# A change to a kernel

A Trainium2 kernel in raw Bass. Each change is traced through the code before it is run; then its result is given, and at the end why.

## The inputs

The reference program's inputs, by name, type and shape:

~~~text
x: float32 [16, 64, 512]
ctx_4096: float32 [16, 64, 512]
fside_Bx32xSxS2_0: float32 [16, 32, 64, 64]
mask_1x1xSxS2_ff0: float32 [1, 1, 64, 64]
mask_BxSxS2_bk0: bool [16, 64, 64]
L0_attn_w_qkv: float32 [512, 6144]
L0_attn_w_o: float32 [4096, 512]
L0_xattn_Wq: float32 [512, 512]
L0_xattn_Wk: float32 [512, 128]
L0_xattn_Wv: float32 [512, 128]
L0_xattn_Wo: float32 [512, 512]
L0_ffn_W_up: float32 [512, 512]
L0_ffn_gate_w: float32 [4, 512]
L0_ffn_expert_bias: float32 [4]
L0_ffn_lora_A: float32 [4, 8, 512]
L0_ffn_lora_B: float32 [4, 512, 8]
L1_attn_eta: float32 [1]
L1_xattn_Wq: float32 [512, 4096]
L1_xattn_Wk: float32 [512, 512]
L1_xattn_Wv: float32 [512, 512]
L1_xattn_Wo: float32 [4096, 512]
L1_ffn_W_base: float32 [512, 512]
L1_ffn_b_base: float32 [512]
L1_ffn_W_router: float32 [8, 512]
L1_ffn_A: float32 [8, 16, 512]
L1_ffn_B: float32 [8, 512, 16]
L2_attn_wq: float32 [512, 512]
L2_attn_bq: float32 [512]
L2_attn_wk: float32 [512, 128]
L2_attn_bk: float32 [128]
L2_attn_wv: float32 [512, 128]
L2_attn_bv: float32 [128]
L2_xattn_q_proj_w: float32 [4096, 512]
L2_xattn_k_proj_w: float32 [1024, 512]
L2_xattn_v_proj_w: float32 [1024, 512]
L2_xattn_o_proj_w: float32 [512, 4096]
L2_xattn_q_norm_w: float32 [128]
L2_xattn_k_norm_w: float32 [128]
L2_ffn_Wq: float32 [64, 512]
L2_ffn_Wr: float32 [48, 64]
L2_ffn_aux_keys: float32 [128, 64]
L2_ffn_aux_values: float32 [128, 512]
L2_ffn_Wvd: float32 [32, 512]
L2_ffn_Wvu: float32 [512, 32]
L2_ffn_Wu1: float32 [128, 512]
L2_ffn_bu1: float32 [128]
L2_ffn_Wu2: float32 [1, 128]
L2_ffn_bu2: float32 [1]
L2_ffn_gate_w1: float32 []
L2_ffn_gate_bias: float32 []
L2_ffn_log_rel: float32 [128]
L3_attn_Wqkv: float32 [512, 544]
L3_attn_Wo: float32 [512, 512]
L3_xattn_Wq: float32 [512, 4096]
L3_xattn_Wk: float32 [512, 4096]
L3_xattn_Wv: float32 [512, 4096]
L3_xattn_Wo: float32 [4096, 512]
L3_ffn_W_org: float32 [512, 512]
L3_ffn_lora_down: float32 [8, 512, 64]
L3_ffn_lora_up: float32 [8, 64, 512]
L3_ffn_lora_keys: float32 [8, 128]
L3_ffn_Wq: float32 [128, 512]
~~~

## The kernel

This version passes the check below. Parts that the changes do not touch are left out, as marked.

~~~python
from contextlib import ExitStack
import math
import numpy as np
import concourse.bass as bass
from concourse import mybir
F32 = mybir.dt.float32
F32R = mybir.dt.float32r
U8 = mybir.dt.uint8
ALU = mybir.AluOpType
ACT = mybir.ActivationFunctionType
AX = mybir.AxisListType
P = 128
BATCH, SEQ, DIM = 16, 64, 512
TOKENS = BATCH * SEQ
CH = DIM // P
TILES = TOKENS // P
HEADS = 32
HD = 128
# ... lines 19 to 25 left out
KV = 8
NR = HEADS // KV
# ... lines 28 to 36 left out
        self.sem, self.begin = sem, begin
    def at(self, n):
        return self.begin + n
class Signals:
    def __init__(self, nc, ctx):
# ... lines 42 to 49 left out
        self.q_done = released("q_done")
        self.k_done = released("k_done")
        self.v_done = released("v_done")
# ... lines 53 to 57 left out
        self.staged = released("staged")
        self.kd_done = released("kd_done")
# ... lines 60 to 75 left out
        self.k_ready = plain("k_ready")
        self.v_ready = plain("v_ready")
# ... lines 78 to 86 left out
        self.rope_step = plain("rope_step")
# ... lines 88 to 128 left out
class Steps:
    def __init__(self, signal, before=0):
        self.of, self.before, self.n = signal, before, 0
    def count(self):
        self.n += 1
        return self.of.sem
    def so_far(self):
        return self.of.at(self.before + self.n)
# ... lines 137 to 158 left out
def norm_vector(nc, dve, g):
    n, steps = g.norm, Steps(g.sig.norm_step)
# ... lines 161 to 180 left out
        bank = g.bank[t % 2]
# ... lines 182 to 194 left out
def wide_attention(nc, g, name, last, w_qo, w_kv, kv_heads, keys, scale, bias=None, mask=None,
                   q_norm=None, k_norm=None, key_mask=None):
    sig, feat, x, bank = g.sig, g.feat, g.x, g.bank
    both, rms = keys == "both", q_norm is not None
# ... lines 199 to 204 left out
    with ExitStack() as ctx:
# ... lines 206 to 276 left out
        with nc.Block() as block:
            @block.sync
            def _(sp):
# ... lines 280 to 303 left out
                with sp.Fori(0, rounds - 1) as i:
                    for n in range(2):
                        sp.wait_ge(sig.o_split.sem, sig.o_split.at(2 * i + n + 1))
                        load_q(2 * i + n + 1)
                        if both and n == 0:
                            sp.wait_ge(sig.k_done.sem, sig.k_done.at(UNITS * i + UNITS))
                            sp.wait_ge(sig.v_done.sem, sig.v_done.at(UNITS * i + UNITS))
# ... lines 311 to 352 left out
            def _(pe):
                def group_in(i, slot):
                    pe.wait_ge(landed(slot).sem, landed(slot).at(per_group * (i + 1)))
                def project_q(i, n):
                    uu, slot, u = BODY * i + n, n // UNITS, n % UNITS
                    if u == 0 and per_group and not rms:
                        group_in(i, slot)
                    for j in range(2):
                        if u == 0:
                            pe.wait_ge(sig.q_split.sem, sig.q_split.at(4 * i + 2 * slot + j + 1))
                        pe.wait_ge(sig.q_done.sem, sig.q_done.at(2 * uu - 1 + j))
                        for hh in range(2):
                            h = 2 * j + hh
                            for c in range(CH):
                                at = (h * CH + c) * HD
                                for n_part, (wp, fp) in enumerate(parts):
                                    mm = nc.tensor.matmul(
                                        bank[j][:, hh * UT:(hh + 1) * UT].rearrange("p (b s) -> p b s", b=UB),
                                        wqo[:, wp, at:at + HD], own[:, fp, c, UB * u:UB * u + UB, :],
                                        start=(c == 0 and n_part == 0), stop=(c == CH - 1 and n_part == 2))
                        mm.then_inc(sig.q_ready.sem, 1)
                def project_k(i, n):
                    slot, u = (0 if both else n // UNITS), n % UNITS
                    kr = k_round(i, n)
                    if both and n == 0:
                        pe.wait_ge(sig.kv_in.sem, sig.kv_in.at(16 * (i + 1)))
                    if rms:
                        pe.wait_ge(sig.keys_taken.sem, sig.keys_taken.at(kr))
                    else:
                        pe.wait_ge(sig.k_done.sem, sig.k_done.at(kbanks * kr))
                    if both or kbanks == 2:
                        pe.wait_ge(sig.v_done.sem, sig.v_done.at(kbanks * kr))
                    if rms:
                        if u == 0:
                            group_in(i, slot)
                        for tt in range(2):
                            for c in range(CH):
                                mm = nc.tensor.matmul(
                                    bank[2][:, tt * HD:(tt + 1) * HD],
                                    feat[:, keys, c, UB * u + 2 * tt:UB * u + 2 * tt + 2, :],
                                    wkv[:, slot, c * HD:(c + 1) * HD], start=(c == 0), stop=(c == CH - 1))
                        mm.then_inc(sig.k_ready.sem, 1)
                        return
                    for h in range(kv_heads):
                        for c in range(CH):
                            w = wkv[:, slot, c * kdim + h * HD:c * kdim + (h + 1) * HD]
                            if both:
                                mm = nc.tensor.matmul(bank[2][:, :].rearrange("p (b k s) -> p b k s", k=2, s=SEQ), w,
                                                      feat[:, :, c, UB * u:UB * u + UB, :].rearrange(
                                                          "p k b s -> p b k s"),
                                                      start=(c == 0), stop=(c == CH - 1))
                            else:
                                out = bank[2 + h // 2][:, (h % 2) * UT:(h % 2 + 1) * UT]
                                mm = nc.tensor.matmul(out.rearrange("p (b s) -> p b s", b=UB), w,
                                                      feat[:, keys, c, UB * u:UB * u + UB, :],
                                                      start=(c == 0), stop=(c == CH - 1))
                        if h % 2 == 1 or kv_heads == 1:
                            mm.then_inc(sig.k_ready.sem, 1)
                def project_v(i, n):
                    slot, u = (0 if both else n // UNITS), n % UNITS
                    kr = k_round(i, n)
                    off = CH * kdim
                    if both or kbanks == 2:
                        pe.wait_ge(sig.k_done.sem, sig.k_done.at(kbanks * (kr + 1)))
                    else:
                        pe.wait_ge(sig.v_done.sem, sig.v_done.at(kr))
                    if both:
                        for b in range(UB):
                            for c in range(CH):
                                for k in (CTX, SELF):
                                    mm = nc.tensor.matmul(
                                        value_bank[k * SEQ:(k + 1) * SEQ, b * HD:(b + 1) * HD],
                                        feat[:, k, c, UB * u + b, :], wkv[:, slot, off + c * HD:off + (c + 1) * HD],
                                        start=(c == 0), stop=(c == CH - 1))
                        mm.then_inc(sig.v_ready.sem, 1)
                        return
                    for tt in range(2):
                        for c in range(CH):
                            out = bank[2 + tt][:, :] if kbanks == 2 else bank[3][:, tt * HD:(tt + 1) * HD]
                            mm = nc.tensor.matmul(
                                out, feat[:, keys, c, UB * u + 2 * tt:UB * u + 2 * tt + 2, :],
                                wkv[:, slot, off + c * kdim:off + (c + 1) * kdim],
                                start=(c == 0), stop=(c == CH - 1))
                        if kbanks == 2 or tt == 1:
                            mm.then_inc(sig.v_ready.sem, 1)
# ... lines 438 to 453 left out
                def scores(i, n):
                    uu, u = BODY * i + n, n % UNITS
                    pe.wait_ge(sig.q_done.sem, sig.q_done.at(2 * uu + 2))
# ... lines 457 to 476 left out
                def turn_probs(i, n):
                    uu = BODY * i + n
                    for half in range(halves):
                        pe.wait_ge(sig.p_ready.sem, sig.p_ready.at(halves * uu + half + 1))
                        pe.wait_ge(sig.pt_done.sem, sig.pt_done.at(halves * uu + half))
                        for blk in range(4):
                            mm = nc.tensor.transpose(bank[5][:, blk * P:(blk + 1) * P],
                                                     probs[:, half, blk * P:(blk + 1) * P], g.ident[:])
                        mm.then_inc(sig.pt_ready.sem, 1)
                def weighted_values(i, n):
                    uu, u, par = BODY * i + n, n % UNITS, n % 2
                    pe.wait_ge(sig.pt_done.sem, sig.pt_done.at(halves * (uu + 1)))
                    if n < UNITS or not both:
                        pe.wait_ge(sig.v_done.sem, sig.v_done.at(kbanks * (k_round(i, n) + 1)))
                    pe.wait_ge(sig.added.sem, sig.added.at(2 * uu))
                    for b2 in range(2):
                        for bp in range(2):
                            out = bank[6 + b2]
                            if both:
                                mm = nc.tensor.matmul(out[:, bp * UT:(bp + 1) * UT], v[:, u, 2 * bp + b2, :],
                                                      p_t[:, bp, b2 * UT:(b2 + 1) * UT], start=True, stop=True)
                                continue
                            rows = slice(b2 * SEQ, (b2 + 1) * SEQ)
                            if kv_heads == 1:
                                mm = nc.tensor.matmul(out[:, bp * UT:(bp + 1) * UT], v[rows, par, bp, :],
                                                      p_t[rows, 0, bp * UT:(bp + 1) * UT], start=True, stop=True)
                                continue
                            for h in range(GH):
                                mm = nc.tensor.matmul(
                                    out[:, bp * UT + h * SEQ:bp * UT + (h + 1) * SEQ],
                                    v[rows, par, bp, h * HD:(h + 1) * HD],
                                    p_t[rows, 0, bp * UT + h * SEQ:bp * UT + (h + 1) * SEQ], start=True, stop=True)
                        mm.then_inc(sig.o_ready.sem, 1)
# ... lines 510 to 523 left out
                def step(front, back):
                    new_keys = front and (front[1] < UNITS or not both)
                    if front and rms:
                        project_k(*front)
                    if front:
                        project_q(*front)
                    if new_keys and not rms:
                        project_k(*front)
                    if back:
                        turn_probs(*back)
                    if new_keys:
                        project_v(*front)
                    if back:
                        weighted_values(*back)
# ... lines 538 to 548 left out
            def _(act):
                def queries(i, n):
                    uu = BODY * i + n
                    for j in range(2):
                        act.wait_ge(sig.q_ready.sem, sig.q_ready.at(2 * uu + j + 1))
                        if rms:
# ... lines 555 to 557 left out
                            nc.scalar.mul(q_t[:, 2 * j:2 * j + 2, :].rearrange("p h s -> p (h s)"),
                                          bank[j][:, :], q_w[:, 0:1]).then_inc(sig.q_done.sem, 1)
                        else:
                            nc.scalar.copy(q_t[:, 2 * j:2 * j + 2, :].rearrange("p h s -> p (h s)"),
                                           bank[j][:, :]).then_inc(sig.q_done.sem, 1)
                def keys_out(i, n):
                    kr = k_round(i, n)
                    if rms:
                        act.wait_ge(sig.k_ready.sem, sig.k_ready.at(kr + 1))
# ... lines 567 to 572 left out
                    for j in range(kbanks):
                        act.wait_ge(sig.k_ready.sem, sig.k_ready.at(kbanks * kr + j + 1))
# ... lines 575 to 636 left out
            def _(dve):
                head_steps = Steps(sig.dve_step)
# ... lines 639 to 662 left out
                def values(i, n):
                    kr = k_round(i, n)
                    for j in range(kbanks):
                        dve.wait_ge(sig.v_ready.sem, sig.v_ready.at(kbanks * kr + j + 1))
# ... lines 667 to 672 left out
                        nc.vector.tensor_copy(dst, src).then_inc(sig.v_done.sem, 1)
# ... lines 674 to 688 left out
                def softmax(i, n):
                    uu = BODY * i + n
                    for half in range(halves):
                        steps = Steps(sig.dve_step, head + per_unit * uu + before_exp * half)
# ... lines 693 to 738 left out
                    for half in range(halves):
                        steps = Steps(sig.dve_step, head + per_unit * uu + before_exp * halves + after_exp * half)
# ... lines 741 to 790 left out
def narrow_attention(nc, g, name, last, weights, keys, scale, bias=None, rope=None, out_proj=True):
    sig, feat, x, bank = g.sig, g.feat, g.x, g.bank
    nbody = 2
    rounds = TILES // nbody
    blocks = KV // 2
    wk_at, wv_at, wo_at = CH * DIM, CH * (DIM + P), CH * (DIM + 2 * P)
    vcols = 2 * (ND + 1)
    with ExitStack() as ctx:
# ... lines 799 to 801 left out
        ks = sb("ks", [P, 2, CH, P])
        q_t = sb("q_t", [P, 2, NR, P])
# ... lines 804 to 814 left out
        attn = sb("attn", [P, HEADS, ND])
        attn_t = sb("attn_t", [P, NR, P])
        if bias is not None:
            bias_sb = sb("bias", [P, NR, 512])
        if rope is not None:
            consts = sb("consts", [P, rope.shape[1]])
            rot = consts[:, 0:P]
            cos, sin = consts[:, P:P + SEQ], consts[:, P + SEQ:P + 2 * SEQ]
            at = P + 2 * SEQ
            q_bias, k_bias, v_bias = consts[:, at:at + NR], consts[:, at + NR:at + NR + 1], \
                consts[:, at + NR + 1:at + NR + 1 + P]
            turned_q = sb("turned_q", [P, NR * P])
            turned_k = sb("turned_k", [P, P])
        loads = 16 * (3 + (bias is not None) + (rope is not None))
        score_bank_free = sig.s_read if bias is not None else sig.shifted
        o_banks = (bank[3], bank[7])
        def o_block(r, jj):
            n = r * blocks + jj
            return (o_banks[0], n) if r < NR - 1 else (o_banks[1], n - (NR - 1) * blocks)
        def pipeline(engine, step):
            step(None, (0, 0), None)
            step((0, 0), (0, 1), None)
            with engine.Fori(0, rounds - 1) as i:
                step((i, 1), (i + 1, 0), (i, 0))
                step((i + 1, 0), (i + 1, 1), (i, 1))
            step((rounds - 1, 1), None, (rounds - 1, 0))
            step(None, None, (rounds - 1, 1))
        def own_batches(i, n):
            return bass.ds(2 * (nbody * i + n), 2)
        with nc.Block() as block:
            @block.sync
            def _(sp):
                sp.dma_start(head_of[:], g.t["head_of"]).then_inc(sig.small_in.sem, 16)
                sp.dma_start(half_of[:], g.t["half_of"]).then_inc(sig.small_in.sem, 16)
                if rope is not None:
                    sp.dma_start(consts[:], rope).then_inc(sig.small_in.sem, 16)
                sp.dma_start(w[:], weights).then_inc(sig.small_in.sem, 16)
                if bias is not None:
                    sp.dma_start(bias_sb[:].rearrange("p r c -> p (r c)"), bias).then_inc(sig.small_in.sem, 16)
                if last:
                    norm_sync(nc, sp, g)
            @block.gpsimd
            def _(pool):
# ... lines 858 to 880 stand in the diff
                    mm.then_inc(sig.k_ready.sem, 1)
                def project_q(i, n, chunks):
                    uu = nbody * i + n
                    if chunks[0] == 0:
                        if out_proj:
                            pe.wait_ge(sig.added.sem, sig.added.at(uu - 1))
                        if rope is not None:
                            pe.wait_ge(sig.kd_done.sem, sig.kd_done.at(uu))
                        pe.wait_ge(sig.q_done.sem, sig.q_done.at(uu))
                    for r in chunks:
                        for c in range(CH):
                            mm = nc.tensor.matmul(bank[0][:, r * P:(r + 1) * P].rearrange("p (b s) -> p b s", b=2),
                                                  w[:, c * DIM + r * P:c * DIM + (r + 1) * P],
                                                  feat[:, SELF, c, own_batches(i, n), :],
                                                  start=(c == 0), stop=(c == CH - 1))
                    if chunks[-1] == NR - 1:
                        mm.then_inc(sig.q_ready.sem, 1)
                def rotate(i, n):
                    uu = nbody * i + n
                    pe.wait_ge(sig.q_done.sem, sig.q_done.at(uu + 1))
                    nc.tensor.matmul(bank[1][:, :], rot, q_t[:, n % 2, :, :].rearrange("p r s -> p (r s)"),
                                     start=True, stop=True)
                    nc.tensor.matmul(bank[0][:, 0:P], rot, k_t[:], start=True, stop=True).then_inc(
                        sig.rotated.sem, 1)
                def scores(i, n, r):
                    uu = nbody * i + n
                    if r == 0:
                        pe.wait_ge(sig.kd_done.sem, sig.kd_done.at(uu + 1))
                        if rope is None:
                            pe.wait_ge(sig.q_done.sem, sig.q_done.at(uu + 1))
                    ss = NR * uu + r
                    pe.wait_ge(score_bank_free.sem, score_bank_free.at(ss - 1))
                    for b in range(2):
                        mm = nc.tensor.matmul(bank[4 + r % 2][b * SEQ:(b + 1) * SEQ, :],
                                              q_t[:, n % 2, r, b * SEQ:(b + 1) * SEQ],
                                              k_diag[:, n % 2, b, :, :].rearrange("p h k -> p (h k)"),
                                              start=True, stop=True)
                    mm.then_inc(sig.s_ready.sem, 1)
                def turn_probs(i, n, r):
                    ss = NR * (nbody * i + n) + r
                    pe.wait_ge(sig.exp_done.sem, sig.exp_done.at(ss + 1))
                    pe.wait_ge(sig.pt_done.sem, sig.pt_done.at(ss))
                    for jj in range(blocks):
                        mm = nc.tensor.transpose(bank[6][:, jj * P:(jj + 1) * P],
                                                 probs[:, r % 2, jj * P:(jj + 1) * P], g.ident[:])
                    mm.then_inc(sig.pt_ready.sem, 1)
                def weighted_values(i, n, r):
                    uu = nbody * i + n
                    ss = NR * uu + r
                    if r == 0:
                        pe.wait_ge(sig.v_done.sem, sig.v_done.at(uu + 1))
                        pe.wait_ge(sig.o_done.sem, sig.o_done.at(uu))
                    pe.wait_ge(sig.pt_done.sem, sig.pt_done.at(ss + 1))
                    for jj in range(blocks):
                        ob, at_block = o_block(r, jj)
                        for b in range(2):
                            mm = nc.tensor.matmul(
                                ob[b * SEQ:(b + 1) * SEQ, at_block * vcols:(at_block + 1) * vcols],
                                p_t[:, jj * P + b * SEQ:jj * P + (b + 1) * SEQ],
                                v_diag[:, n % 2, b, jj, :, :].rearrange("p h d -> p (h d)"),
                                start=True, stop=True)
                    if r == NR - 1:
                        mm.then_inc(sig.o_ready.sem, 1)
                def turn_output(i, n):
                    uu = nbody * i + n
                    pe.wait_ge(sig.o_done.sem, sig.o_done.at(uu + 1))
                    pe.wait_ge(sig.attn_taken.sem, sig.attn_taken.at(uu))
                    for r in range(NR):
                        mm = nc.tensor.transpose(bank[1][:, r * P:(r + 1) * P],
                                                 attn[:, r * KV:(r + 1) * KV, :].rearrange("p h d -> p (h d)"),
                                                 g.ident[:])
                    mm.then_inc(sig.attn_turned.sem, 1)
                def project_out(i, n, queries_too):
                    uu = nbody * i + n
                    pe.wait_ge(sig.attn_taken.sem, sig.attn_taken.at(uu + 1))
                    if queries_too:
                        pe.wait_ge(sig.q_done.sem, sig.q_done.at(uu + 2))
                    for r in range(NR):
                        mm = nc.tensor.matmul(bank[0][:, :], attn_t[:, r, :],
                                              w[:, wo_at + r * DIM:wo_at + (r + 1) * DIM],
                                              start=(r == 0), stop=(r == NR - 1))
                    mm.then_inc(sig.y_ready.sem, 1)
                pe.wait_ge(sig.small_in.sem, sig.small_in.at(loads))
                def step(unit, ahead, back):
                    late = rope is None
                    if unit:
                        scores(*unit, 0)
                        scores(*unit, 1)
# ... lines 969 to 975 stand in the diff
                        weighted_values(*unit, 0)
                    if back and out_proj:
                        project_out(*back, unit is not None)
                    if ahead and not late:
                        project_q(*ahead, range(NR))
                    if unit:
# ... lines 982 to 999 stand in the diff
            @block.scalar
            def _(act):
                def stage(i, n):
                    nc.scalar.copy(ks[:, n % 2, :, :].rearrange("p c (b s) -> p c b s", s=SEQ),
                                   feat[:, keys, :, own_batches(i, n), :]).then_inc(sig.staged.sem, 1)
                def queries(i, n):
                    uu = nbody * i + n
                    act.wait_ge(sig.q_ready.sem, sig.q_ready.at(uu + 1))
                    if rope is None:
                        nc.scalar.copy(q_t[:, n % 2, :, :].rearrange("p r s -> p (r s)"), bank[0][:, :]).then_inc(
                            sig.q_done.sem, 1)
                        return
                    for r in range(NR):
                        nc.scalar.activation(q_t[:, n % 2, r, :], bank[0][:, r * P:(r + 1) * P], ACT.Identity,
                                             bias=q_bias[:, r:r + 1])
                    nc.scalar.activation(k_t[:], bank[2][:, 0:P], ACT.Identity, bias=k_bias).then_inc(
                        sig.q_done.sem, 1)
                def exponentials(i, n, r):
                    ss = NR * (nbody * i + n) + r
                    act.wait_ge(sig.shifted.sem, sig.shifted.at(ss + 1))
                    nc.scalar.activation(probs[:, r % 2, :], shifted[:, r % 2, :], ACT.Exp,
                                         scale=1.0 if bias is not None else scale).then_inc(sig.exp_done.sem, 1)
                def turned(i, n, r):
                    ss = NR * (nbody * i + n) + r
                    act.wait_ge(sig.pt_ready.sem, sig.pt_ready.at(ss + 1))
                    nc.scalar.copy(p_t[:], bank[6][:, :]).then_inc(sig.pt_done.sem, 1)
                def output(i, n):
                    uu = nbody * i + n
                    act.wait_ge(sig.attn_turned.sem, sig.attn_turned.at(uu + 1))
                    nc.scalar.copy(attn_t[:].rearrange("p r s -> p (r s)"), bank[1][:, :]).then_inc(
                        sig.attn_taken.sem, 1)
                act.wait_ge(sig.small_in.sem, sig.small_in.at(loads))
                def step(unit, ahead, back):
                    if ahead:
                        stage(*ahead)
                    if unit:
                        exponentials(*unit, 0)
                    if back and out_proj:
                        output(*back)
                    if unit:
                        exponentials(*unit, 1)
                        turned(*unit, 0)
                        exponentials(*unit, 2)
                    if ahead and rope is not None:
                        queries(*ahead)
                    if unit:
                        turned(*unit, 1)
                        exponentials(*unit, 3)
                        turned(*unit, 2)
                        turned(*unit, 3)
                    if ahead and rope is None:
                        queries(*ahead)
                pipeline(act, step)
                if not last:
                    norm_scalar(nc, act, g)
            @block.vector
# ... lines 1056 to 1066 stand in the diff
                        dve.wait_ge(sig.rope_step.sem, steps.so_far())
                        vals = v_sum[:]
                    nc.vector.tensor_tensor(
                        v_diag[:, n % 2, :, :, :, 0:ND].rearrange("p b j h d -> p (b j) h d"),
                        vals.rearrange("p (bj h d) -> p bj h d", h=2, d=ND),
                        over(half_of[:], (1, 2 * blocks), (3, ND)), ALU.mult).then_inc(sig.v_done.sem, 1)
# ... lines 1073 to 1078 stand in the diff
                        dve.wait_ge(sig.rotated.sem, sig.rotated.at(uu + 1))
                        nc.vector.tensor_tensor(turned_q[:].rearrange("p (a s) -> p a s", s=SEQ),
                                                bank[1][:, :].rearrange("p (a s) -> p a s", s=SEQ),
                                                over(sin, (1, 2 * NR)), ALU.mult).then_inc(steps.count(), 1)
                        nc.vector.tensor_tensor(turned_k[:].rearrange("p (a s) -> p a s", s=SEQ),
                                                bank[0][:, 0:P].rearrange("p (a s) -> p a s", s=SEQ),
                                                over(sin, (1, 2)), ALU.mult).then_inc(steps.count(), 1)
                        q_rows = own_q.rearrange("p r (b s) -> p (r b) s", s=SEQ)
                        k_rows = k_t[:].rearrange("p (b s) -> p b s", s=SEQ)
                        nc.vector.tensor_tensor(q_rows, q_rows, over(cos, (1, 2 * NR)), ALU.mult).then_inc(
                            steps.count(), 1)
                        nc.vector.tensor_tensor(k_rows, k_rows, over(cos, (1, 2)), ALU.mult).then_inc(
                            steps.count(), 1)
                        dve.wait_ge(sig.rope_step.sem, steps.so_far())
                        q_flat = own_q.rearrange("p r s -> p (r s)")
                        nc.vector.tensor_tensor(q_flat, q_flat, turned_q[:], ALU.add).then_inc(steps.count(), 1)
                        nc.vector.tensor_tensor(k_t[:], k_t[:], turned_k[:], ALU.add).then_inc(steps.count(), 1)
                        dve.wait_ge(sig.rope_step.sem, steps.so_far())
                        key = k_t[:]
                    for b in range(2):
                        ins = nc.vector.tensor_tensor(k_diag[:, n % 2, b, :, :],
                                                      over(key[:, b * SEQ:(b + 1) * SEQ], (1, KV)),
                                                      over(head_of[:], (2, SEQ)), ALU.mult)
                    ins.then_inc(sig.kd_done.sem, 1)
                def softmax(i, n, r):
                    ss = NR * (nbody * i + n) + r
                    dve.wait_ge(sig.s_ready.sem, sig.s_ready.at(ss + 1))
                    raw = bank[4 + r % 2][:, :]
                    sh = shifted[:, r % 2, :]
                    m = mx[:, r % 2, :]
                    src = raw
                    if bias is not None:
                        nc.vector.scalar_tensor_tensor(sh, raw, scale, bias_sb[:, r, :], ALU.mult, ALU.add).then_inc(
                            sig.s_read.sem, 1)
                        dve.wait_ge(sig.s_read.sem, sig.s_read.at(ss + 1))
                        src = sh
                    rows = src.rearrange("p (h k) -> p h k", k=SEQ)
                    nc.vector.tensor_reduce(m, rows, AX.X, ALU.max).then_inc(sig.row_max.sem, 1)
                    dve.wait_ge(sig.row_max.sem, sig.row_max.at(ss + 1))
                    nc.vector.tensor_tensor(sh.rearrange("p (h k) -> p h k", k=SEQ), rows, over(m, (2, SEQ)),
                                            ALU.subtract).then_inc(sig.shifted.sem, 1)
                def normalise(i, n):
                    uu = nbody * i + n
                    steps = Steps(sig.row_sum, 2 * uu)
                    dve.wait_ge(sig.o_ready.sem, sig.o_ready.at(uu + 1))
                    first = (NR - 1) * KV
                    parts = [(o_banks[0][:, 0:first * (ND + 1)], 0, first),
                             (o_banks[1][:, 0:KV * (ND + 1)], first, HEADS)]
                    for ob, lo, hi in parts:
                        rows = ob.rearrange("p (h d) -> p h d", d=ND + 1)
                        nc.vector.reciprocal(recip[:, lo:hi], rows[:, :, ND]).then_inc(steps.count(), 1)
                    dve.wait_ge(sig.row_sum.sem, steps.so_far())
                    for ob, lo, hi in parts:
                        rows = ob.rearrange("p (h d) -> p h d", d=ND + 1)
                        ins = nc.vector.tensor_tensor(attn[:, lo:hi, :], rows[:, :, 0:ND],
                                                      over(recip[:, lo:hi], (2, ND)), ALU.mult)
                    ins.then_inc(sig.o_done.sem, 1)
                    if not out_proj:
                        dve.wait_ge(sig.o_done.sem, sig.o_done.at(uu + 1))
                        tile = x[:, bass.ds(uu, 1), :].rearrange("p t (k r d) -> p (t r) k d", k=KV, r=NR)
                        nc.vector.tensor_tensor(tile, tile, attn[:].rearrange("p (r k) d -> p r k d", r=NR),
                                                ALU.add).then_inc(sig.added.sem, 1)
                def add(i, n):
                    uu = nbody * i + n
                    dve.wait_ge(sig.y_ready.sem, sig.y_ready.at(uu + 1))
                    tile = x[:, bass.ds(uu, 1), :].rearrange("p t c -> p (t c)")
                    nc.vector.tensor_tensor(tile, tile, bank[0][:, :], ALU.add).then_inc(sig.added.sem, 1)
                head = Steps(sig.dve_step)
                dve.wait_ge(sig.small_in.sem, sig.small_in.at(loads))
                nc.vector.memset(v_diag[:], 0.0).then_inc(head.count(), 1)
                dve.wait_ge(sig.dve_step.sem, head.so_far())
                for par in range(2):
                    for h in range(2):
                        nc.vector.tensor_copy(v_diag[:, par, :, :, h, ND:ND + 1].rearrange("p b j d -> p (b j) d"),
                                              over(half_of[:, h:h + 1], (1, 2 * blocks))).then_inc(head.count(), 1)
                dve.wait_ge(sig.dve_step.sem, head.so_far())
                def step(unit, ahead, back):
                    if back:
                        normalise(*back)
                    if unit:
                        softmax(*unit, 0)
                        softmax(*unit, 1)
                    if ahead and rope is None:
                        spread_values(*ahead)
                        spread_keys(*ahead)
                    if unit:
# ... lines 1165 to 1176 stand in the diff
def routed_ffn(nc, g, name, last, weights, low, experts, rank, chosen, scaling, expert_bias=None, out_bias=None):
    sig, feat, x, bank = g.sig, g.feat, g.x, g.bank
    er = experts * rank
    cols = DIM + experts + er
    per_bank = 512 // er
    with ExitStack() as ctx:
        def sb(what, shape, dt=F32):
            return ctx.enter_context(nc.sbuf_tensor(f"{name}_{what}", shape, dt))
        w = sb("w", [P, CH, cols])
        up = sb("up", [er, DIM])
        before = sb("before", [P, experts, experts])
        logits = sb("logits", [P, TILES, experts])
        larger = sb("larger", [P, TILES, experts, experts])
        equal = sb("equal", [P, TILES, experts, experts])
        place = sb("place", [P, TILES, experts])
        weight = sb("weight", [P, TILES, experts])
        powers = sb("powers", [P, TILES, experts])
        top = sb("top", [P, TILES])
        z = sb("z", [P, 2, er])
        z_t = sb("z_t", [er, 2, P])
        if expert_bias is not None:
            e_bias = sb("e_bias", [P, experts])
        if out_bias is not None:
            o_bias = sb("o_bias", [P, DIM])
        loads = 16 * (3 + (expert_bias is not None) + (out_bias is not None))
        turn_banks = (bank[0], bank[7])
        with nc.Block() as block:
            @block.sync
            def _(sp):
                sp.dma_start(w[:].rearrange("p c n -> p (c n)"), weights).then_inc(sig.small_in.sem, 16)
                sp.dma_start(up[:], low).then_inc(sig.small_in.sem, 16)
                sp.dma_start(before[:].rearrange("p a b -> p (a b)"), g.t["before%d" % experts]).then_inc(
                    sig.small_in.sem, 16)
                if expert_bias is not None:
                    sp.dma_start(e_bias[:], expert_bias).then_inc(sig.small_in.sem, 16)
                if out_bias is not None:
                    sp.dma_start(o_bias[:], out_bias).then_inc(sig.small_in.sem, 16)
                if last:
                    norm_sync(nc, sp, g)
            @block.gpsimd
            def _(pool):
                if out_bias is not None:
# ... lines 1219 to 1270 left out
            def _(dve):
                steps = Steps(sig.dve_step)
# ... lines 1273 to 1332 left out
def unlike_attention(nc, g, name, last, eta):
    sig, feat, x, bank = g.sig, g.feat, g.x, g.bank
    per_bank = 512 // P
    with ExitStack() as ctx:
# ... lines 1337 to 1349 left out
        with nc.Block() as block:
# ... lines 1351 to 1398 left out
            def _(dve):
                steps = Steps(sig.dve_step)
# ... lines 1401 to 1431 left out
def memory_ffn(nc, g, name, last):
    sig, feat, x, bank = g.sig, g.feat, g.x, g.bank
# ... lines 1434 to 1437 left out
    with ExitStack() as ctx:
# ... lines 1439 to 1475 left out
        with nc.Block() as block:
# ... lines 1477 to 1499 left out
            def _(pe):
# ... lines 1501 to 1515 left out
                mm.then_inc(sig.k_ready.sem, 1)
                for n in range(2):
                    pe.wait_ge(sig.q_done.sem, sig.q_done.at(n + 1))
# ... lines 1519 to 1521 left out
                nc.tensor.matmul(bank[7][:, :], down[:], w_vu[:], start=True, stop=True).then_inc(
                    sig.v_ready.sem, 1)
# ... lines 1524 to 1542 left out
                for n in range(groups):
# ... lines 1544 to 1549 left out
                    for tt in range(four):
                        t = n * four + tt
                        if t == 0:
                            pe.wait_ge(sig.v_done.sem, sig.v_done.at(1))
# ... lines 1554 to 1560 left out
            def _(act):
                for n in range(2):
                    act.wait_ge(sig.q_ready.sem, n + 1)
                    nc.scalar.copy(q_t[:, n * 512:(n + 1) * 512], bank[n][0:BOTTLE, :]).then_inc(sig.q_done.sem, 1)
                act.wait_ge(sig.k_ready.sem, 1)
# ... lines 1566 to 1571 left out
                act.wait_ge(sig.v_ready.sem, 1)
                nc.scalar.copy(slot_values[:], bank[7][:, :]).then_inc(sig.v_done.sem, 1)
# ... lines 1574 to 1600 left out
            def _(dve):
                steps = Steps(sig.dve_step)
# ... lines 1603 to 1692 left out
def mixed_ffn(nc, g, name, last):
    sig, feat, x, bank = g.sig, g.feat, g.x, g.bank
# ... lines 1695 to 1697 left out
    with ExitStack() as ctx:
# ... lines 1699 to 1713 left out
        with nc.Block() as block:
# ... lines 1715 to 1725 left out
            def _(pe):
# ... lines 1727 to 1759 left out
                pe.wait_ge(sig.q_done.sem, sig.q_done.at(1))
# ... lines 1761 to 1783 left out
            def _(act):
                act.wait_ge(sig.q_ready.sem, 1)
                nc.scalar.mul(q_t[:], bank[7][:, 0:BATCH], 1.0 / SEQ).then_inc(sig.q_done.sem, 1)
# ... lines 1787 to 1792 left out
            def _(dve):
                steps = Steps(sig.dve_step)
# ... lines 1795 to 1832 left out
def build(nc, t, out):
    with ExitStack() as ctx:
# ... lines 1835 to 1841 left out
        g.bank = [ctx.enter_context(nc.psum_tensor(f"bank{n}", [P, 512], F32)) for n in range(8)]
        g.out_written = Signal(ctx.enter_context(nc.semaphore("out_written")), 0)
        loaded = ctx.enter_context(nc.semaphore("loaded"))
        g.sig = Signals(nc, ctx)
# ... lines 1846 to 1859 left out
        stages = [
# ... lines 1861 to 1869 left out
            lambda last: narrow_attention(nc, g, "l2a", last, t["l2a_w"], SELF, narrow, rope=t["l2a_consts"],
# ... lines 1871 to 1882 left out
def wide_inputs(arrays, name, wq, wk, wv, wo, kv_heads):
# ... lines 1884 to 1887 left out
    kv = [w.reshape(CH, P, n, kv_heads * HD).transpose(2, 1, 0, 3).reshape(n, P, -1) for w in (wk, wv)]
    arrays[name + "_kv"] = np.concatenate(kv, axis=2)
# ... lines 1890 to 1897 left out
def narrow_inputs(wq, wk, wv, wo):
    q = wq.reshape(CH, P, KV, NR, ND).transpose(1, 0, 3, 2, 4).reshape(P, -1)
    kv = [m.reshape(CH, P, P).transpose(1, 0, 2).reshape(P, -1) for m in (wk, wv)]
    parts = [q] + kv
    if wo is not None:
        parts.append(wo.reshape(KV, NR, ND, DIM).transpose(0, 2, 1, 3).reshape(P, -1))
    return np.concatenate(parts, axis=1)
def linear_bias():
# ... lines 1906 to 1909 left out
    b = b.reshape(KV, NR, SEQ, SEQ).transpose(2, 1, 0, 3).reshape(SEQ, -1)
# ... lines 1911 to 1947 left out
def lay_out(i):
# ... lines 1949 to 1975 left out
    bq = i["L2_attn_bq"].reshape(KV, NR, ND).transpose(0, 2, 1).reshape(P, NR)
# ... lines 1977 to 1995 left out
~~~

## The check

Each version is built for the chip and then run in the instruction-level simulator with its race detector on. The run must end, and the outputs must be finite and agree with the reference within bounds. A version can fail by a data race, a semaphore race, a deadlock, NaN or inf, wrong values, a read of memory that it has not written, or a refusal by the build. The simulator fills memory that was never written with NaN and refuses most reads of bytes that still belong to an earlier tile.

## Change 1, to the kernel above

~~~diff
--- before.py
+++ after.py
@@ -858,23 +858,28 @@
                 norm_pool(nc, pool, g)
             @block.tensor
             def _(pe):
-                def project_kv(i, n):
+                def project_v(i, n, b):
                     uu = nbody * i + n
-                    pe.wait_ge(sig.staged.sem, sig.staged.at(uu + 1))
-                    kv = bank[2]
+                    if b == 0:
+                        pe.wait_ge(sig.staged.sem, sig.staged.at(uu + 1))
+                        pe.wait_ge(sig.kd_done.sem, sig.kd_done.at(uu))
+                        pe.wait_ge(sig.v_done.sem, sig.v_done.at(uu))
+                        if rope is not None:
+                            pe.wait_ge(sig.q_done.sem, sig.q_done.at(uu + 1))
+                    for c in range(CH):
+                        for dup in range(2):
+                            mm = nc.tensor.matmul(
+                                bank[2][dup * SEQ:(dup + 1) * SEQ, (2 + b) * P:(3 + b) * P],
+                                ks[:, n % 2, c, b * SEQ:(b + 1) * SEQ],
+                                w[:, wv_at + c * P:wv_at + (c + 1) * P], start=(c == 0), stop=(c == CH - 1))
+                    if b == 1:
+                        mm.then_inc(sig.v_ready.sem, 1)
+                def project_k(i, n):
+                    uu = nbody * i + n
                     pe.wait_ge(sig.kd_done.sem, sig.kd_done.at(uu))
                     pe.wait_ge(sig.v_done.sem, sig.v_done.at(uu))
-                    if rope is not None:
-                        pe.wait_ge(sig.q_done.sem, sig.q_done.at(uu))
-                    for b in range(2):
-                        for c in range(CH):
-                            for dup in range(2):
-                                nc.tensor.matmul(
-                                    kv[dup * SEQ:(dup + 1) * SEQ, 2 * P + b * P:2 * P + (b + 1) * P],
-                                    ks[:, n % 2, c, b * SEQ:(b + 1) * SEQ],
-                                    w[:, wv_at + c * P:wv_at + (c + 1) * P], start=(c == 0), stop=(c == CH - 1))
                     for c in range(CH):
-                        mm = nc.tensor.matmul(kv[:, 0:P].rearrange("p (b s) -> p b s", b=2),
+                        mm = nc.tensor.matmul(bank[2][:, 0:P].rearrange("p (b s) -> p b s", b=2),
                                               w[:, wk_at + c * P:wk_at + (c + 1) * P],
                                               feat[:, keys, c, own_batches(i, n), :],
                                               start=(c == 0), stop=(c == CH - 1))
@@ -969,7 +974,10 @@
                     if back and out_proj:
                         turn_output(*back)
                     if ahead:
-                        project_kv(*ahead)
+                        if late:
+                            project_v(*ahead, 0)
+                            project_v(*ahead, 1)
+                        project_k(*ahead)
                     if unit:
                         turn_probs(*unit, 0)
                         scores(*unit, 2)
@@ -982,18 +990,17 @@
                         turn_probs(*unit, 1)
                         scores(*unit, 3)
                         weighted_values(*unit, 1)
-                        turn_probs(*unit, 2)
-                    if ahead and late:
-                        project_q(*ahead, range(NR // 2))
                     if ahead and not late:
                         rotate(*ahead)
-                    if unit:
-                        weighted_values(*unit, 2)
-                        turn_probs(*unit, 3)
-                    if ahead and late:
-                        project_q(*ahead, range(NR // 2, NR))
-                    if unit:
-                        weighted_values(*unit, 3)
+                    for r in (2, 3):
+                        if unit:
+                            turn_probs(*unit, r)
+                        if ahead and late:
+                            project_q(*ahead, range((r - 2) * NR // 2, (r - 1) * NR // 2))
+                        if ahead and not late:
+                            project_v(*ahead, r - 2)
+                        if unit:
+                            weighted_values(*unit, r)
                 pipeline(pe, step)
                 if not last:
                     norm_tensor(nc, pe, g)
@@ -1056,11 +1063,10 @@
             def _(dve):
                 def spread_values(i, n):
                     uu = nbody * i + n
-                    dve.wait_ge(sig.k_ready.sem, sig.k_ready.at(uu + 1))
+                    dve.wait_ge(sig.v_ready.sem, sig.v_ready.at(uu + 1))
                     vals = bank[2][:, 2 * P:4 * P]
                     if rope is not None:
                         steps = Steps(sig.rope_step, 7 * uu)
-                        dve.wait_ge(sig.q_done.sem, sig.q_done.at(uu + 1))
                         nc.vector.tensor_tensor(v_sum[:].rearrange("p (b c) -> p b c", b=2),
                                                 vals.rearrange("p (b c) -> p b c", b=2), over(v_bias, (1, 2)),
                                                 ALU.add).then_inc(steps.count(), 1)
@@ -1073,6 +1079,7 @@
                 def spread_keys(i, n):
                     uu = nbody * i + n
                     key = bank[2][:, 0:P]
+                    dve.wait_ge(sig.k_ready.sem, sig.k_ready.at(uu + 1))
                     if rope is not None:
                         steps = Steps(sig.rope_step, 7 * uu + 1)
                         own_q = q_t[:, n % 2, :, :]
@@ -1165,12 +1172,11 @@
                         softmax(*unit, 2)
                     if back and out_proj:
                         add(*back)
-                    if ahead and rope is not None:
-                        spread_values(*ahead)
                     if unit:
                         softmax(*unit, 3)
                     if ahead and rope is not None:
                         spread_keys(*ahead)
+                        spread_values(*ahead)
                 pipeline(dve, step)
                 dve.wait_ge(sig.added.sem, sig.added.at(TILES))
                 norm_vector(nc, dve, g)
~~~

### Trace

1. The hunks, in order.
 - Hunk 1 (tensor): `project_kv` becomes `project_v(i, n, b)` (bank 2 columns 256:512, reads `ks`, increments `v_ready`) and `project_k` (bank 2 columns 0:128, increments `k_ready`). The rope wait on `q_done` moves from `at(uu)` in the joint function to `at(uu + 1)` in `project_v`.
 - Hunk 2 (tensor step): without rope, v0, v1, then k. With rope, only k.
 - Hunk 3 (tensor step): the loop `for r in (2, 3)` holds `turn_probs`, the late `project_q` halves, rope's `project_v(r - 2)` and `weighted_values`.
 - Hunk 4 (vector): `spread_values` waits on `v_ready` and drops its `q_done` wait.
 - Hunk 5 (vector): `spread_keys` waits on `k_ready`.
 - Hunk 6 (vector step): with rope, `spread_values` moves from before `softmax(*unit, 3)` to after `spread_keys`.

2. Shapes and operands in hunk 1. For b=0 the output columns are `(2 + b) * P` = 256:384, for b=1 they are 384:512. Each `dup` writes rows 0:64 or 64:128. These are the old regions, each inside one 2 KiB bank. `ks[:, n % 2, c, b*64:(b+1)*64]` and the `wv_at` slice are the old operands too. The loop order (c outside dup, b outermost) leaves the two `dup` groups in different quadrants, and groups b=0 and b=1 follow one another. A `first_mm` clears bits, not data, so the finished k group in columns 0:128 keeps its values when v starts later. Legal.

3. The chunks in hunk 3. For r=2, `range(0 * 4 // 2, 1 * 4 // 2)` is 0:2. For r=3 it is 2:4. `project_q` sees `chunks[0] == 0` first and `chunks[-1] == 3` last, so one `q_ready` per unit remains. With unit None only the ahead calls run. The order of `turn_probs(2)`, q, `weighted_values(2)`, `turn_probs(3)`, q, `weighted_values(3)` equals the old one. Same as before for the late path.

4. Can rope's `project_v` write bank 2 while the scalar engine reads `bank[2][:, 0:P]` into `k_t`? It waits `q_done.at(uu + 1)`, and that increment sits on the activation which reads bank 2. `rotate` ahead of it already needs the same value. For unit 0: `project_k`, `project_q`, `q_ready`, `queries` gives `q_done` 1, `rotate`, then `project_v`. The bank is free, and no cycle forms here.

5. Does `project_k` with rope still have cover after losing `q_done.at(uu)`? It waits `kd_done.at(uu)`. The vector engine increments that in `spread_keys(uu-1)` only after waiting `rotated.at(uu)`, and `rotate(uu-1)` follows a wait on `q_done.at(uu)`. The previous read of `bank[2][:, 0:P]` is therefore finished. `v_done.at(uu)` covers the previous values read. Also, did the queries for this unit see finished keys? They wait `q_ready`. `project_q` comes after `project_k` in program order, and the Trainium skill's TensorE page has matmuls completing in program order. Closed.

6. Is `ks` safe against `stage`? `ks` has two slots. `stage(uu+2)` rewrites slot n at the start of its scalar step; its body has no wait of its own. The preceding scalar step includes `turned(unit, 3)` for unit uu, which needs `turn_probs(unit, 3)`. On the tensor queue, `project_v(uu, 1)` was issued a whole step earlier, with ordered completion. The slot is no longer being read. Closed.

7. Late path, vector against tensor. The tensor engine runs `project_v(0)`, `project_v(1)` with `v_ready`, then `project_k` into bank 2 columns 0:128. `spread_values` now waits only `v_ready.at(uu + 1)` and reads bank 2 columns 256:512. What holds `project_k(uu)` off that read? Its waits are `kd_done.at(uu)` and `v_done.at(uu)`, both from the previous unit. Nothing orders the two, although their bytes are disjoint. The skill's PSUM page states that a TensorE write and a VectorE read of one bank and quadrant at once raise `PSUM_COLLISION` even at disjoint columns. This is a real hazard wherever `rope is None`. Whether such a stage runs before l2a stands in left-out lines of `stages`; the one printed call has `rope=t["l2a_consts"]`.

8. Rope path, vector counts. `spread_values` opens `Steps(sig.rope_step, 7 * uu)` and makes one increment. `spread_keys` opens `Steps(sig.rope_step, 7 * uu + 1)` and makes four increments, a wait, two more, and another wait. The sum is 7 per unit, and the base `+ 1` stands for the value increment that used to come first. Hunk 6 now calls `spread_keys(*ahead)` before `spread_values(*ahead)`. Were the bases changed? Both `Steps` lines are context in the diff, so no.

9. Unit 0 by hand. `rope_step` is `plain`; the literal waits `act.wait_ge(sig.q_ready.sem, n + 1)` and `k_ready.sem, 1` suggest `begin` 0 for such signals, and in any case `begin` is common to every wait here. In `step(None, (0, 0), None)` the vector engine enters `spread_keys` with the count at begin+0.
 - It waits `k_ready` 1 and `rotated` 1, both supplied by steps 4 and 5.
 - `turned_q`, `turned_k`, `q_rows` and `k_rows` increment to begin+4.
 - `dve.wait_ge(sig.rope_step.sem, steps.so_far())` asks for before 1 + n 4 = begin+5.

 Who makes the fifth? The two adds come after this wait on the same queue, and the increment on `v_sum` is in `spread_values`, later still. The printed code has no increment of `rope_step` on another engine.

10. Could `begin` hide the missing one? If the semaphore stood one above `begin` on entry, the earlier order's wait for begin+1 on `v_sum` would be met without that write, and the old `spread_keys` waits would be loose by one too. That would be an unordered read of `v_sum` in a version that passes the race detector. So the count is exact, and begin+4 never meets begin+5.

11. What the others do. The tensor engine finishes `project_v` for unit 0, then `scores(*unit, 0)` waits `kd_done.at(1)`, which the blocked vector engine never supplies. The scalar engine stops in `exponentials` on `shifted.at(1)`. No engine can free the vector queue. No middle or last trip is reached: the loop body of `pipeline` never starts. Had it passed, the wait in `spread_values` for 7uu+1 would have been met too early as well, the same mistake from the other side.

12. Weighing. The `rope_step` wait in l2a's first unit cannot be met on any schedule. The bank 2 overlap of step 7 is a second fault, and it would be met earlier only if a narrow stage without rope runs before l2a and the detector counts disjoint columns of one bank. The certain fault ranks first, so the forecast is a hang at the first `spread_keys` of l2a.

Verdict before the run: it deadlocks (chance of passing: 2 in 100).

### Result

The version failed with a data race.

~~~text
PsumBankConflict: PSUM bank conflict (core 0): DVE READ(bank2) and the earlier PE WRITE(bank2) both use PSUM bank 2, partitions 0-31, and nothing orders them: the earlier instruction is PE instruction #3508 and engine DVE is only synchronized with PE instructions through #3504.
Prior Instruction I-3421 :  PE Matmult out=[dt.float32@bank2_set:[[512, 128], [1, 128]]] in=[dt.float32@feat_set+3072:[[8192, 128], [1, 128]], dt.float32@l0x_w_set+2432:[[5120, 128], [1, 128]]] start_tensor_calc=False stop_tensor_calc=True tile_size=(128, 128) tile_position=(0, 0)  update:S[k_ready]++1
Current Instruction I-4330 : DVE TensorTensor wait:S[v_ready]>=1 out=[dt.float32@l0x_v_diag_set:[[544, 128], [17, 16], [1, 16]]] in=[dt.float32@bank2_set+256:[[512, 128], [1, 256]], dt.float32@l0x_half_of_set:[[2, 128], [0, 8], [1, 2], [0, 16]]] op=AluOpType.mult  update:S[v_done]++1
~~~

## Trying a fix

Step 7: DVE is synchronized through PE #3504, the `v_ready` matmul, while the four bank 2 `project_k` matmuls end at #3508. `spread_values` must also await `k_ready` when `rope is None`. Steps 8 and 9 need bases `7 * uu` for keys and `7 * uu + 6` for values.

~~~diff
--- before.py
+++ after.py
@@ -1065,7 +1065,9 @@
                     uu = nbody * i + n
                     dve.wait_ge(sig.v_ready.sem, sig.v_ready.at(uu + 1))
+                    if rope is None:
+                        dve.wait_ge(sig.k_ready.sem, sig.k_ready.at(uu + 1))
                     vals = bank[2][:, 2 * P:4 * P]
                     if rope is not None:
-                        steps = Steps(sig.rope_step, 7 * uu)
+                        steps = Steps(sig.rope_step, 7 * uu + 6)
                         nc.vector.tensor_tensor(v_sum[:].rearrange("p (b c) -> p b c", b=2),
                                                 vals.rearrange("p (b c) -> p b c", b=2), over(v_bias, (1, 2)),
@@ -1082,5 +1084,5 @@
                     dve.wait_ge(sig.k_ready.sem, sig.k_ready.at(uu + 1))
                     if rope is not None:
-                        steps = Steps(sig.rope_step, 7 * uu + 1)
+                        steps = Steps(sig.rope_step, 7 * uu)
                         own_q = q_t[:, n % 2, :, :]
                         dve.wait_ge(sig.rotated.sem, sig.rotated.at(uu + 1))
~~~

Without rope, the values read now follows the last key matmul, and `project_k` needs nothing from that read, so no cycle forms. With rope, the key waits ask for 7uu+4 and 7uu+6 and the value wait for 7uu+7, each supplied by then. The remaining risk is the rope path, which the first run may not have reached: its late `staged` wait allows later increments, but these follow the counted one on the same engine. Chance of passing: 88 in 100.

The patched version passed the check.

The pass confirms the added `k_ready` wait and the two new `rope_step` bases together; neither hunk was tested alone, and the patched version was not run on a chip. The patch cures both faults. It gives up the overlap of the values read with the key matmuls where `rope is None`. Calling `project_k(*ahead)` before the two `project_v` calls on that branch would be another place to mend.

## Why change 1 failed

The deciding rule is bank by quadrant, not bytes. The message states it, and the Trainium skill's PSUM page agrees, including at disjoint columns. Before the change, `k_ready` sat on the last matmul of the joint function, after values and keys, and `spread_values` waited for it.

The second fault's rule is that a count's base must follow the order of the calls on its engine. On a chip, overlap would raise `PSUM_COLLISION`, and the read could return wrong data.

The trace in hindsight. Step 7 found the exact pair. Step 12 named the condition rightly, "only if a narrow stage without rope runs before l2a and the detector counts disjoint columns of one bank", but took neither part as given. The message settles both doubts: its tensors belong to `l0x`, which reached the fault first, and the detector applies the bank and quadrant rule that step 7 cites for the chip. What is false is step 12's forecast of a hang in `l2a` as the first failure, and with it the verdict that the version deadlocks. It ranked the hang first as the certain fault, although the order is missing in every unit with keys and values to project in a stage without rope, on any schedule.

The second fault, steps 8 to 11, recounts correctly as a hang in `l2a`. It was not seen in a run, since the first check stopped in `l0x`. The patched version mends it as well, so its pass does not show the hang by itself.

No step visited `rotate` moving ahead of `turn_probs(*unit, 2)`; `queries` precedes `turned(*unit, 1)` on the scalar queue, after `exponentials(*unit, 2)`, so no cycle forms there.

To carry over. When one semaphore over a PSUM bank is split in two, check on each branch that every TensorE write into that bank and quadrant is ordered before or after the read, not only the writes to the columns that are read. When two faults are found, rank them by which stage reaches its fault first; where the list of stages is cut, the printed code does not settle that order.
